# A change to a kernel

A Trainium2 kernel in raw Bass. Each change is traced through the code before it is run; then its result is given, and at the end why.

## The inputs

From the reference program:

~~~python
kernel_name = 'mk_flamingo_gated_d1_seqx_r2_9a48d0'
~~~

The reference program's inputs, by name, type and shape:

~~~text
x: float32 [16, 224, 512]
ctx_1024: float32 [16, 750, 512]
g_xattn: float32 [1]
g_ffn: float32 [1]
L0_ffn_gate_w: float32 [512, 8]
L0_ffn_w1: float32 [8, 512, 256]
L0_ffn_w2: float32 [8, 256, 512]
L0_ffn_w3: float32 [8, 512, 256]
~~~

## The kernel

This version passes the check below. Parts that the changes do not touch are left out, as marked.

~~~python
import concourse.bass as bass
from concourse import mybir
from contextlib import ExitStack
import numpy as np
F32 = mybir.dt.float32
F16 = mybir.dt.float16
I32 = mybir.dt.int32
U32 = mybir.dt.uint32
ALU = mybir.AluOpType
ACT = mybir.ActivationFunctionType
AX = mybir.AxisListType
B, S, D = 16, 224, 512
C = 750
E, HID, TOPK = 8, 256, 2
# ... lines 15 to 17 left out
TOP = 15
BIAS, MANT = 127, 23
# ... lines 20 to 23 left out
P = 128
TT = S // 2
CR, NC = 125, 6
NQ = NC // 2
CS = CR + 1
CM = CR // 16 * 16
KD = D // P
KH = HID // P
EB = T // P
TRASH = E * EB
NB = (T * TOPK) // P + E - 1
PEEL = 3
AHEAD = 3
PEEL2 = 27
APART = 3
MAPPED = 12 * S * TOPK
NBM = NB + AHEAD
# ... lines 41 to 43 left out
def hold(eng, sem, value):
    eng.wait_ge(sem, value)
    eng.nop(nofuse=True)
def later(i, n):
    return not isinstance(i, int) or i >= n
class Seq:
    def __init__(self, eng, sem, base=0):
        self.eng, self.sem, self.base, self.n = eng, sem, base, 0
    def done(self, ins):
        self.n += 1
        return ins.then_inc(self.sem, 1)
    def hold(self):
        hold(self.eng, self.sem, self.base + self.n)
    def settle(self):
        self.eng.wait_ge(self.sem, self.base + self.n)
def build(nc, x, ctx, g_xattn, g_ffn, gate_w, w1, w2, w3, out):
    xf_dram = nc.dram_tensor("xf_rows", (T + P, D), F32).ap()
    table = nc.dram_tensor("route_table", ((TRASH + 1) * P, 2), I32).ap()
    st = ExitStack()
    with st:
        def sb(name, shape, dt=F32):
            return st.enter_context(nc.sbuf_tensor(name, shape, dt))
        def ps(name, shape, dt=F32):
            return st.enter_context(nc.psum_tensor(name, shape, dt))
        def sem(name):
# ... lines 69 to 82 stand in the diff
        ident = sb("ident", [P, P])
        ident16 = sb("ident16", [P, P], F16)
        lower = sb("lower", [TT, TT], F16)
        ones = sb("ones", [P, P])
# ... lines 87 to 93 left out
        g_tanh = sb("g_tanh", [P, 2])
        ctx_raw = sb("ctx_raw", [P, NC, D])
# ... lines 96 to 102 stand in the diff
        exp_f = sb("exp_f", [P, 2])
        exp_i = exp_f[:, 1:2].bitcast(I32)
        w_exp = sb("w_exp", [P, 2])
        w_exp_i = w_exp[:, 1:2].bitcast(I32)
# ... lines 107 to 114 left out
        xn = sb("xn", [TT, 2, D])
# ... lines 116 to 141 left out
        route = [sb(f"route{u}", [TT, 2, TOPK, 2], I32) for u in range(2)]
        gap = xn[0:1, 1, 0:E]
        cnt_i = xn[0:1, 1, E:2 * E].bitcast(I32)
        sums = xn[0:1, 1, 2 * E:2 * E + 4 * (E // 2 + E + 1)].rearrange("p (n c) -> p n c", n=4)
# ... lines 146 to 153 stand in the diff
        words = [b[:, :].bitcast(I32) for b in ctxT_buf]
        init_i = words[1][:, 0:TRASH + 1]
        init_t = words[1][:, 512:512 + 2 * (TRASH + 1)].rearrange("p (n c) -> p n c", c=2)
        zeros = words[1][:, 1024:1024 + D].bitcast(F32)
        xg = [ctx_raw[:, a, :] for a in range(AHEAD)]
        y_sb = [ctx_raw[:, AHEAD + u, :] for u in range(2)]
        xgT = [[ctxT_buf[u][:, h * KD * P:(h + 1) * KD * P] for h in range(2)] for u in range(2)]
        sg, hh = (words[u][:, 1024:1024 + HID].bitcast(F32) for u in range(2))
        hhT = [ctxT_buf[0][:, 4096 + h * KH * P:4096 + (h + 1) * KH * P] for h in range(2)]
        bank = [ps(f"bank{n}", [P, 512]) for n in range(8)]
# ... lines 164 to 170 stand in the diff
        consts = sem("consts")
        pool_seq = sem("pool_seq")
# ... lines 173 to 176 left out
        ctx_loaded = [sem(f"ctx_loaded{q}") for q in range(NQ)]
        ctx_sum_ready, ctx_tot_made, ctx_gsum_ready, ctx_scaled, all_scaled = (sem(n) for n in ("ctx_sum_ready", "ctx_tot_made", "ctx_gsum_ready", "ctx_scaled", "all_scaled"))
# ... lines 179 to 186 stand in the diff
        xn_ready = sem("xn_ready")
        small_made, small_ready = sem("small_made"), sem("small_ready")
# ... lines 189 to 196 left out
        blocks_numbered = sem("blocks_numbered")
# ... lines 198 to 201 left out
        gathered = [sem(f"gathered{a}") for a in range(AHEAD)]
        xgT_made, xgT_ready = sem("xgT_made"), sem("xgT_ready")
        xgT_high, hhT_high = sem("xgT_high"), sem("hhT_high")
        up_made, sg_ready, hh_ready = sem("up_made"), sem("sg_ready"), sem("hh_ready")
# ... lines 206 to 246 stand in the diff
            with eng.Fori(0, (NB - PEEL2) // RING) as it:
                for b in range(PEEL2, PEEL2 + RING):
                    body(it * RING + b, b % RING, it + b // RING, lambda d, b=b: it * (RING // 2) + (b + d) // 2)
        block = st.enter_context(nc.Block())
        @block.sync
        def _(sp):
            def load_x(i, u):
                sp.dma_start(x_sb[u][:, :, :], x[bass.ds(i * S, S), :].rearrange("(p t) d -> p t d", p=TT)).then_inc(x_loaded[u], 16)
            def load_ctx(i, q):
                rows = ctx[bass.ds(i * C, C), :].rearrange("(p c) d -> p c d", c=NC)
# ... lines 257 to 266 stand in the diff
                load_ctx(0, q)
            load_x(1, 1)
            sp.wait_ge(consts, 1)
            sp.dma_start(table.rearrange("(p n) c -> p n c", p=P), init_t[:, :, :]).then_inc(table_ready, 16)
            sp.dma_start(out[T:T + P, :], zeros).then_inc(table_ready, 16)
            sp.dma_start(xf_dram[T:T + P, :], zeros).then_inc(table_ready, 16)
# ... lines 273 to 279 stand in the diff
            def store_norm(j):
                sp.wait_ge(xf_ready, j * 2 + 2)
                sp.dma_start(xf_dram[bass.ds(j * S, S), :].rearrange("(p t) d -> p t d", p=TT), xf[:, :, :]).then_inc(xf_stored, 16)
            def step(i, u, h, load_two=True):
                if later(i, 1):
                    store_rows(i - 1)
                    load_x(i + 1, 1 - u)
                if load_two:
# ... lines 288 to 312 stand in the diff
                sp.wait_ge(routed[v], 16 * MAPPED // (2 * TT))
            sp.wait_ge(x2_stored, 16 * MAPPED // (TOPK * S))
            sp.wait_ge(xf_stored, 16 * MAPPED // (TOPK * S))
            sp.nop().then_inc(phase2, 1)
            def load_meta(b, n, half):
                if not (isinstance(b, int) and b < RING):
                    sp.wait_ge(added[n % 2], half * 16 - (RING // 2 - 1) * 16)
                row = sp.value_load(bmap[0:1, 1, bass.ds(b, 1)], min_val=0, max_val=TRASH)
                sp.dma_start(meta[n][:, :], table[bass.ds(row * P, P), :]).then_inc(meta_loaded[n], 16)
# ... lines 322 to 330 left out
            sp.wait_ge(x2_stored, 16 * B)
            sp.wait_ge(xf_stored, 16 * B)
            sp.wait_ge(map_ready, 2)
            for v in range(2):
                sp.wait_ge(routed[v], 16 * 2 * TOPK * B // 2)
            sp.nop().then_inc(phase2, 1)
# ... lines 337 to 343 left out
            for u in range(2):
                sp.wait_ge(added[u], 16 * len(range(u, NB, 2)))
        @block.gpsimd
        def _(pool):
# ... lines 348 to 362 left out
            seq.hold()
            seq.done(g.affine_select(out=lower[:, :], in_=lower[:, :], compare_op=ALU.is_gt, fill=0.0, base=0, pattern=[[1, TT]], channel_multiplier=-1))
            seq.done(g.memset(euler[:, :], float(np.e)))
            seq.done(g.memset(R[:, :, :], 0.0))
# ... lines 367 to 374 stand in the diff
                seq.hold()
                g.tensor_tensor(rstd[:, at:at + 2], ve[:, at:at + 2], neg_half[:, at:at + 2], ALU.pow).then_inc(out_ready, 1)
            def scale_from(gmax, inv, s, bits=0):
                seq.done(g.tensor_scalar(exp_i, gmax.bitcast(I32), 0.5 ** (MANT + 1), None, ALU.mult))
# ... lines 379 to 386 left out
            def context_scale(i):
                hold(pool, ctx_gsum_ready, i + 1)
# ... lines 389 to 394 stand in the diff
                    ins = g.tensor_tensor(ex[:, :, :].rearrange("p t e -> p (t e)"), euler[:, :], dl[:, :, :].rearrange("p t e -> p (t e)"), ALU.pow)
# ... lines 396 to 418 left out
            def step(i, u, h):
                two = not isinstance(i, int) or i + 2 < B
                context_scale(i + 1)
# ... lines 422 to 429 stand in the diff
                if later(i, 2):
# ... lines 431 to 437 stand in the diff
            def gather(b, n, lap):
                hold(pool, meta_loaded[n], lap * 16 + 16)
                src = xf_dram[0:MAPPED // TOPK, :] if isinstance(b, int) and b < PEEL2 else xf_dram
                g.indirect_dma_start(out=xg[n % AHEAD], out_offset=None, in_=src,
                                     in_offset=bass.IndirectOffsetOnAxis(ap=meta[n][:, 0:1], axis=0)).then_inc(gathered[n % AHEAD], 16)
            def scatter(b, n):
# ... lines 444 to 449 left out
                g.indirect_dma_start(out=out, out_offset=bass.IndirectOffsetOnAxis(ap=meta[n][:, 0:1], axis=0),
                                     in_=y_sb[n % 2], in_offset=None, compute_op=ALU.add).then_inc(added[n % 2], 16)
# ... lines 452 to 480 left out
            for a in range(AHEAD):
                pool.wait_ge(gathered[a], 16 * len(range(a, NBM, AHEAD)))
# ... lines 483 to 485 left out
        def _(act):
            a = nc.scalar
            def ctx_squares(i, q):
                act.wait_ge(ctx_loaded[q], i * 32 + 32)
                if later(i, 1) or q:
                    act.wait_ge(ctx_sum_ready, i * NQ + q)
# ... lines 492 to 504 stand in the diff
                a.activation(weight_at(kind, e, 0), raw(n, kind), ACT.Square, accum_out=w_sum[:, :]).then_inc(w_sum_ready, 1)
            def ctx_tot_out(i):
                act.wait_ge(ctx_tot_made, i + 1)
# ... lines 508 to 520 stand in the diff
                    act.wait_ge(attn_part, i * NQ - NQ)
                c = slice(2 * q, 2 * q + 2)
                a.activation(ctx_part[u][0][:, c, :], ctx_raw[0:CR, c, :], ACT.Copy, scale=ctx_s[u][0:CR, q:q + 1].bitcast(F32)).then_inc(ctx_high, 1)
            def ctxT_out(i, u, c):
                act.wait_ge(ctxT_made, i * NC + c + 1)
                a.activation(ctxT[u][:, :, c * CS:c * CS + CR], T_half[c % 2], ACT.Copy).then_inc(ctxT_ready, 1)
            def gelu(i, u, q):
                n, m = i * NQ + q, (u + q) % 2
                act.wait_ge(h_made, n + 1)
                if q == 0:
                    act.wait_ge(factors_ready, i + 1)
                if later(i, 1) or q == 2:
                    act.wait_ge(a_split, n - 1)
                a.activation(a_f[m][:, :], H_ps[m][0:CR, 0:2 * S], ACT.Gelu_apprx_tanh, scale=h_s[u][0:CR, q:q + 1]).then_inc(a_ready, 1)
                act.wait_ge(a_ready, n + 1)
                if later(i, 1):
                    act.wait_ge(attn_part, n + 1 - NQ)
                a.activation(a_part[0][:, 2 * q:2 * q + 2, :].rearrange("p c s -> p (c s)"), a_f[m][:, :], ACT.Copy, scale=a_s[u][0:CR, q:q + 1]).then_inc(a_high, 1)
            def xfT_out(idx, t, src=X_ps):
                act.wait_ge(small_made, idx + 1)
                a.activation(xfT[:, t, :, :], src[:, 0:KD * TT].rearrange("p (k r) -> p k r", k=KD), ACT.Copy).then_inc(small_ready, 1)
            def xnT_high(idx, u, t, bank=X_ps):
                act.wait_ge(small_made, idx + 1)
# ... lines 544 to 550 stand in the diff
            act.wait_ge(g_loaded, 32)
# ... lines 552 to 567 left out
            def step(i, u, h):
# ... lines 569 to 571 left out
                if not later(i, 1):
# ... lines 573 to 581 left out
                    ctx_high_part(1, 1, 1)
# ... lines 583 to 639 stand in the diff
            def rows_high(b, u):
                act.wait_ge(xgT_made, b + 1)
                a.activation(xgT[u][0], T_ps[u][:, :], ACT.Copy, scale=2.0 ** X_BITS).then_inc(xgT_high, 1)
            def hid_high(b):
                act.wait_ge(hhT_made, b + 1)
                a.activation(hhT[0], bank[6][:, 0:KH * P], ACT.Copy).then_inc(hhT_high, 1)
            rows_high(0, 0)
            def y_out(b, u, half):
# ... lines 648 to 650 left out
                a.activation(y_sb[u], O_ps[u][:, :], ACT.Copy, scale=cols[u][:, 1:2]).then_inc(y_ready, 1)
            def step2(b, n, lap, half):
# ... lines 653 to 660 left out
                a.activation(sg, H_ps[u][:, 0:HID], ACT.Silu, scale=cols[u][:, 0:1]).then_inc(sg_ready, 1)
# ... lines 662 to 669 left out
        def _(dve):
            v = nc.vector
            seq = Seq(dve, dve_seq)
            def start_table():
# ... lines 674 to 676 left out
                v.tensor_scalar(init_t[:, :, 0], init_i, float(T), None, ALU.add).then_inc(consts, 1)
# ... lines 678 to 686 left out
            def context_factors(i, u):
                dve.wait_ge(ctx_scaled, i * NQ + NQ)
# ... lines 689 to 695 left out
            def context_low(i, u, q):
                dve.wait_ge(ctx_high, i * NQ + q + 1)
                c = slice(2 * q, 2 * q + 2)
                v.scalar_tensor_tensor(ctx_part[u][1][:, c, :], ctx_raw[0:CR, c, :], ctx_s[u][0:CR, q:q + 1].bitcast(F32), ctx_part[u][0][:, c, :],
                                       ALU.mult, ALU.subtract).then_inc(ctx_split, 1)
            def a_low(i, u, q):
                m = (u + q) % 2
                dve.wait_ge(a_high, i * NQ + q + 1)
                c = slice(2 * q, 2 * q + 2)
                high, low = (a_part[h][:, c, :].rearrange("p c s -> p (c s)") for h in range(2))
                v.scalar_tensor_tensor(low, a_f[m][:, :], a_s[u][0:CR, q:q + 1], high, ALU.mult, ALU.subtract).then_inc(a_split, 1)
# ... lines 707 to 716 left out
            def xnT_low(i, idx, u, t, bank=X_ps):
                dve.wait_ge(xn_high, i * 2 + t + 1)
                src = bank[:, 0:KD * TT].rearrange("p (k r) -> p k r", k=KD)
                high, low = (xnT[u][:, h, :, t * TT:(t + 1) * TT] for h in range(2))
                v.scalar_tensor_tensor(low, src, 2.0 ** X_BITS, high, ALU.mult, ALU.subtract).then_inc(small_ready, 1)
# ... lines 722 to 727 left out
            def stats2(j):
                dve.wait_ge(x2_ready, j * 2 + 2)
                norm_stats(x2, mv2, mv2_ready)
            def norm2(j):
# ... lines 732 to 736 left out
                for t in range(2):
                    v.tensor_scalar(xf[:, t, :], x2[:, t, :], mv2[:, t, 0:1], rstd[:, 2 + t:3 + t], ALU.subtract, ALU.mult).then_inc(xf_ready, 1)
            def route_top(j):
# ... lines 740 to 749 left out
                v.tensor_tensor(dl[:, :, :], mx[:, :, :], mx[:, :, 0:1].to_broadcast([TT, 2, E]), ALU.subtract).then_inc(dl_ready, 1)
# ... lines 751 to 758 left out
                v.tensor_tensor(R[:, 1, :], R[:, 0, :], M[:, 0, :], ALU.add).then_inc(mask_ready, 1)
            def route_scores(j, u):
# ... lines 761 to 769 left out
                v.tensor_scalar(tok[:, :], tok[:, :], float(S), None, ALU.add).then_inc(route_ready, 1)
            def route_pos(j, u, hj):
                if later(j, 2):
                    dve.wait_ge(routed[u], hj * (16 * 2 * TOPK))
                dve.wait_ge(rank_made, j + 1)
                seq.done(v.tensor_tensor(R[:, 0, :], R[:, 1, :], M[:, 1, :], ALU.add))
                v.tensor_tensor(pos_e[:, :, :], rk_ps.rearrange("p (t e) -> p t e", t=2),
                                ebase[:, :].rearrange("p (o e) -> p o e", o=1).to_broadcast([TT, 2, E]), ALU.add).then_inc(pos_read, 1)
                dve.wait_ge(pos_read, j + 1)
                seq.settle()
                for k in range(TOPK):
                    seq.done(v.tensor_tensor(pos_o[:, :, k, :], pos_e[:, :, :], oh[:, :, k, :], ALU.mult))
                seq.settle()
                seq.done(v.reduce_sum(pos_f[:, :], pos_o[:, :, :, :].rearrange("p t k e -> p (t k) e"), AX.X))
                seq.settle()
                seq.done(v.tensor_copy(pos_i[u][:, :], pos_f[:, :]))
            def weight_scale(n, kind, e):
                dve.wait_ge(w_gsum_ready, n + 1)
                seq.done(v.tensor_scalar(w_exp_i, w_gsum[:, :].bitcast(I32), 0.5 ** (MANT + 1), None, ALU.mult))
# ... lines 789 to 804 stand in the diff
            context_low(0, 0, 0)
            xnT_low(0, 0, 0, 0)
            xnT_low(0, 1, 0, 1, L_ps)
# ... lines 808 to 811 left out
            def step(i, u, h):
# ... lines 813 to 857 stand in the diff
            nblk, first = sums[:, 0, E // 2 + 1:], sums[:, 3, E // 2:]
# ... lines 859 to 876 left out
            def first_map():
                dve.wait_ge(blocks_numbered, 2)
# ... lines 879 to 901 left out
            def rest_rows():
# ... lines 903 to 905 left out
                seq.done(v.tensor_scalar(bmap[:, 1, PEEL2:NBM], m_r[:, 0:rest], float(TRASH), None, ALU.add))
                write_map(PEEL2, rest, 1)
                one(v.tensor_tensor(m_same[:, 0:rest], m_same[:, 0:rest], m_t[:, 0:rest], ALU.mult))
# ... lines 909 to 926 stand in the diff
            Qe = Q[:, :].rearrange("p (e c) -> p e c", c=3)
            dve.wait_ge(w_split, 3 * E)
            seq.done(v.tensor_scalar(Qe[:, :, 0], inv[:, 0, :], 2.0 ** -X_BITS, None, ALU.mult))
# ... lines 930 to 959 left out
            def rows_low(b, u):
                dve.wait_ge(xgT_high, b + 1)
                v.scalar_tensor_tensor(xgT[u][1], T_ps[u][:, :], 2.0 ** X_BITS, xgT[u][0], ALU.mult, ALU.subtract).then_inc(xgT_ready, 1)
            def hid_low(b):
                dve.wait_ge(hhT_high, b + 1)
                v.tensor_tensor(hhT[1], bank[6][:, 0:KH * P], hhT[0], ALU.subtract).then_inc(hhT_ready, 1)
            rows_low(0, 0)
            def step2(b, n, lap, half):
# ... lines 968 to 973 left out
                v.tensor_copy(cols[u][:, 2:3], Q[:, bass.ds(e * 3 + 2, 1)]).then_inc(cols_ready, 1)
# ... lines 975 to 981 left out
                v.scalar_tensor_tensor(hh, H_ps[u][:, HID:2 * HID], cols[u][:, 2:3], sg, ALU.mult, ALU.mult).then_inc(hh_ready, 1)
# ... lines 983 to 987 left out
        def _(pe):
            t_ = nc.tensor
            pe.wait_ge(pool_seq, POOL_IDENT)
            def trans_ctx(i, u, c):
                n = i * NC + c
                pe.wait_ge(ctx_split, i * NQ + c // 2 + 1)
                if later(i, 1) or c >= 2:
                    pe.wait_ge(ctxT_ready, n - 1)
                if c == (0 if later(i, 1) else 2):
                    pe.wait_ge(ctx_gsum_ready, i + 1)
                for h in range(2):
                    for k in range(KD):
                        ins = t_.transpose(T_half[c % 2][:, h * KD + k, :], ctx_part[u][h][:, c, k * P:(k + 1) * P], ident16[0:CR, 0:CR])
                ins.then_inc(ctxT_made, 1)
            def ctx_total(i):
# ... lines 1003 to 1016 stand in the diff
                for k in range(KD):
                    ins = t_.transpose(bank[:, k * TT:(k + 1) * TT], src[:, k * P:(k + 1) * P], ident[0:TT, 0:TT])
                ins.then_inc(small_made, 1)
            def scores(i, u, q):
# ... lines 1021 to 1023 left out
                pe.wait_ge(ctxT_ready, i * NC + 2 * q + 2)
                if later(i, 1) or q == 2:
                    pe.wait_ge(a_ready, n - 1)
# ... lines 1027 to 1031 left out
            def attend(i, u, q, halves=(0, 1)):
                if 0 in halves:
                    pe.wait_ge(a_split, i * NQ + q + 1)
                    if q == 0 and later(i, 1):
                        pe.wait_ge(x2_ready, i * 2)
                for c in (2 * q + half for half in halves):
                    for t in range(2):
                        for ha, hc in PARTS:
                            ins = t_.matmul(O_ps[t][0:TT, :], a_part[ha][:, c, t * TT:(t + 1) * TT], ctx_part[u][hc][:, c, :],
                                            start=c == 0 and (ha, hc) == PARTS[0], stop=c == NC - 1 and (ha, hc) == PARTS[-1])
                if 1 in halves:
                    ins.then_inc(attn_part, 1)
            def rows_norm2(j, idx, t):
                pe.wait_ge(xf_ready, j * 2 + t + 1)
                small_trans(idx, xf[:, t, :])
# ... lines 1047 to 1056 stand in the diff
            def logits(j):
                pe.wait_ge(small_ready, 4 * B if isinstance(j, int) and j == B - 1 else j * 4 + 6)
# ... lines 1059 to 1064 left out
            def rank(j):
# ... lines 1066 to 1069 left out
                t_.matmul(rk_ps, ones16[:, 0:TT], R[:, :, :].rearrange("p t e -> p (t e)"), start=False, stop=True).then_inc(rank_made, 1)
# ... lines 1071 to 1077 left out
            def step(i, u, h):
                w = 1 - u
                scores(i, u, 0)
                if not later(i, 1):
                    for c in range(2, NC):
# ... lines 1083 to 1120 stand in the diff
            def last_step(i, u, h):
# ... lines 1122 to 1137 stand in the diff
            def trans_rows(b, n, lap):
                u, a = n % 2, n % AHEAD
                pe.wait_ge(gathered[a], lap * (16 * RING // AHEAD) + 16 * (n // AHEAD + 1))
# ... lines 1141 to 1154 left out
            def up(b, u, e, first2):
# ... lines 1156 to 1158 left out
                for m, (k, part) in enumerate((k, part) for k in range(KD) for part in PARTS):
                    rows = xgT[u][part[0]][:, k * P:(k + 1) * P]
# ... lines 1161 to 1163 left out
            def down(b, u, e, first2):
                pe.wait_ge(hhT_ready, b + 1)
                pe.wait_ge(*((x2_ready, 2 * B) if first2 else (y_ready, b - 1)))
                for m, (k, part) in enumerate((k, part) for k in range(KH) for part in PARTS):
                    rows = hhT[part[0]][:, k * P:(k + 1) * P]
# ... lines 1169 to 1184 left out
            def step2(b, n, lap, half):
                u = n % 2
                if isinstance(b, int) and b == 0:
                    trans_rows(1, 1, 0)
                    loaded[0] = expert(0)
                    pe.wait_ge(w_split, 3 * E)
# ... lines 1191 to 1201 left out
                    if b == PEEL2 - 1:
                        pe.wait_ge(map_ready, 2)
# ... lines 1204 to 1211 stand in the diff
def kernel(**inputs):
    import concourse.bacc as _bacc
# ... lines 1214 to 1226 left out
~~~

## The check

Each version is built for the chip and then run in the instruction-level simulator with its race detector on. The run must end, and the outputs must be finite and agree with the reference within bounds. A version can fail by a data race, a semaphore race, a deadlock, NaN or inf, wrong values, a read of memory that it has not written, or a refusal by the build. The simulator fills memory that was never written with NaN and refuses most reads of bytes that still belong to an earlier tile.

## Change 1, to the kernel above

~~~diff
--- before.py
+++ after.py
@@ -69,14 +69,14 @@
             return st.enter_context(nc.semaphore(name))
         w13 = sb("w13", [P, E * KD * 2 * 2 * HID], F16)
         w2s = sb("w2s", [P, E * KH * 2 * D], F16)
-        w_raw = sb("w_raw", [P, KD * HID])
+        w_raw = [sb(f"w_raw{u}", [P, KD * HID]) for u in range(2)]
         w_sum = sb("w_sum", [P, 1])
         w_gsum = sb("w_gsum", [P, 1])
-        w_s = sb("w_s", [P, 1], I32)
-        w_si = sb("w_si", [P, 1], I32)
+        w_scales = sb("w_scales", [P, 4], I32)
+        w_s, w_si = ([w_scales[:, 2 * k + u:2 * k + u + 1] for u in range(2)] for k in range(2))
         w_inv = sb("w_inv", [P, 3, E], I32)
         w1_s = sb("w1_s", [P, E])
-        q_tmp = w_raw[:, 0:2 * E].rearrange("p (n e) -> p n e", n=2)
+        q_tmp = w_raw[0][:, 0:2 * E].rearrange("p (n e) -> p n e", n=2)
         Q = sb("Q", [P, E * 3])
         cols = [sb(f"cols{u}", [P, 3]) for u in range(2)]
         gate = sb("gate", [P, KD, E])
@@ -96,7 +96,6 @@
         ctx_part = [[sb(f"ctx_part{u}{h}", [CR, NC, D], F16) for h in range(2)] for u in range(2)]
         ctxT_buf = [sb(f"ctxT{u}", [P, 2 * KD * NC * CS], F16) for u in range(2)]
         ctxT = [b[:, :].rearrange("p (g c) -> p g c", g=2 * KD) for b in ctxT_buf]
-        squares = sb("squares", [P, KD * HID], F16)
         ctx_sum = sb("ctx_sum", [P, NQ])
         ctx_gsum = sb("ctx_gsum", [P, NQ])
         ctx_max = sb("ctx_max", [P, 1])
@@ -146,8 +145,8 @@
         taken = xn[0:1, 1, 128:128 + E]
         m_e, m_r, m_t, m_same = (xn[0:1, 0, n * NBM:(n + 1) * NBM] for n in range(4))
         bmap = sb("bmap", [1, 3, NBM], I32)
-        bidx, landed_at = sb("bidx", [1, NBM]), sb("landed_at", [1, NBM + 2])
-        cnt_mapped, mapped, m_base = sb("cnt_mapped", [1, E]), sb("mapped", [1, E + 1]), sb("m_base", [1, 1])
+        bidx, landed_at, mapped, m_base = (xn[0:1, 0, lo:lo + n] for lo, n in ((4 * NBM, NBM), (5 * NBM, NBM + 2), (6 * NBM + 2, E + 1), (6 * NBM + E + 3, 1)))
+        cnt_mapped = sb("cnt_mapped", [1, E])
         meta_all = sb("meta", [P, RING, 2], I32)
         meta = [meta_all[:, n, :] for n in range(RING)]
         score = [meta[n][:, 1:2].bitcast(F32) for n in range(RING)]
@@ -164,7 +163,7 @@
         T_ps, H_ps, O_ps, X_ps, L_ps = bank[0:2], bank[2:4], bank[4:6], bank[6], bank[7]
         T_half = [t[:, :].bitcast(F16)[:, 0:2 * KD * CS].rearrange("p (g c) -> p g c", g=2 * KD)[:, :, 0:CR] for t in T_ps]
         spare = KD * CS
-        ctx_tot, w_tot = T_ps[0][:, spare:spare + NQ], [t[:, spare + NQ:spare + NQ + 1] for t in T_ps]
+        ctx_tot, w_tot = T_ps[0][:, spare:spare + NQ], L_ps[:, 144:145]
         lg_ps, rk_ps = L_ps[0:TT, 0:2 * E], L_ps[0:TT, 64:64 + 2 * E]
         cnt_ps = L_ps[:, 128:128 + E]
         g_loaded, gate_loaded = sem("g_loaded"), sem("gate_loaded")
@@ -179,8 +178,8 @@
         factors_ready = sem("factors_ready")
         ctx_high, ctx_split = sem("ctx_high"), sem("ctx_split")
         a_high, a_split, xn_high = sem("a_high"), sem("a_split"), sem("xn_high")
-        w_last_loaded = sem("w_last_loaded")
-        w_loaded, w_sum_ready, w_tot_made, w_gsum_ready, w_scaled = (sem(n) for n in ("w_loaded", "w_sum_ready", "w_tot_made", "w_gsum_ready", "w_scaled"))
+        w_loaded = [sem(f"w_loaded{u}") for u in range(2)]
+        w_sum_ready, w_tot_made, w_gsum_ready, w_scaled = (sem(n) for n in ("w_sum_ready", "w_tot_made", "w_gsum_ready", "w_scaled"))
         w_high, w_split, cols_ready = (sem(n) for n in ("w_high", "w_split", "cols_ready"))
         ctxT_made, ctxT_ready = sem("ctxT_made"), sem("ctxT_ready")
         h_made, a_ready, attn_part = sem("h_made"), sem("a_ready"), sem("attn_part")
@@ -206,41 +205,25 @@
         hhT_made, hhT_ready = sem("hhT_made"), sem("hhT_ready")
         y_made, y_ready = sem("y_made"), sem("y_ready")
         added = [sem(f"added{u}") for u in range(2)]
-        def batches(eng, body, seq=None, steps=0, tail=3):
-            for i in range(PEEL):
-                body(i, i % 2, i // 2)
-            pairs = (B - tail - PEEL) // 2
-            with eng.Fori(0, pairs) as it:
-                if seq:
-                    total, seq.base, seq.n = seq.base + seq.n, it * steps + (seq.base + seq.n), 0
-                body(it * 2 + PEEL, PEEL % 2, it + PEEL // 2)
-                body(it * 2 + (PEEL + 1), (PEEL + 1) % 2, it + (PEEL + 1) // 2)
-                if seq:
-                    assert seq.n == steps, seq.n
-            if seq:
-                seq.base, seq.n = total + pairs * steps, 0
-            for i in range(B - tail, B - 1):
+        def batches(eng, body):
+            for i in range(B - 1):
                 body(i, i % 2, i // 2)
         def raw(n, kind):
-            src = ctx_raw[:, AHEAD:AHEAD + 2, :].rearrange("p a d -> p (a d)") if isinstance(n, int) and n == 3 * E - 1 else w_raw[:, :]
-            return src.rearrange("p (k n) -> p k n", k=(KD, KD, KH)[kind])
+            return w_raw[n % 2][:, :].rearrange("p (k n) -> p k n", k=(KD, KD, KH)[kind])
+        def matrix(n):
+            return n, (n - 1) % 3 if n else 2, (n - 1) // 3 if n else E - 1
         def weight_at(kind, e, part):
             if kind == 2:
                 return w2s[:, bass.ds(e * (KH * 2 * D), KH * 2 * D)].rearrange("p (k h n) -> p k h n", k=KH, h=2)[:, :, part, :]
             return w13[:, bass.ds(e * (KD * 4 * HID), KD * 4 * HID)].rearrange("p (k h n) -> p k h n", k=KD, h=2)[:, :, part, kind * HID:(kind + 1) * HID]
-        def first_matrix(body, i, u, h):
-            if not later(i, 1):
-                body(0, 2, E - 1)
-            elif u:
-                body(h * 3 + 1, 0, h)
-            else:
-                body(h * 3, 2, h - 1)
-        def second_matrix(body, i, u, h):
+        def own_matrix(body, i, u, h):
+            body(*matrix(3 * h + u))
+        def split_begin(body, i, u, h):
             if u:
-                body(h * 3 + 2, 1, h)
-        def late_matrix(body, i, u, h):
-            if not u and later(i, 2):
-                body(h * 3 - 1, 1, h - 1)
+                body(*matrix(3 * h + 2))
+        def split_end(body, i, u, h):
+            if not u and i >= 2:
+                body(*matrix(3 * h - 1))
         def blocks(eng, body):
             for b in range(PEEL2):
                 body(b, b % RING, b // RING, lambda d, b=b: (b + d) // 2)
@@ -257,10 +240,10 @@
                 for p in (slice(0, CM), slice(CM, CR)):
                     sp.dma_start(ctx_raw[p, 2 * q:2 * q + 2, :], rows[p, 2 * q:2 * q + 2, :]).then_inc(ctx_loaded[q], 16)
             def load_weight(n, kind, e):
-                if later(n, 1):
-                    sp.wait_ge(w_split, n)
+                if later(n, 2):
+                    sp.wait_ge(w_split, n - 1)
                 src, rows, k = ((w1, D, KD), (w3, D, KD), (w2, HID, KH))[kind]
-                sp.dma_start(w_raw[:, :].rearrange("p (k n) -> p k n", k=k), src[bass.ds(e * rows, rows), :].rearrange("(k p) n -> p k n", p=P)).then_inc(w_loaded, 16)
+                sp.dma_start(raw(n, kind), src[bass.ds(e * rows, rows), :].rearrange("(k p) n -> p k n", p=P)).then_inc(w_loaded[n % 2], 16)
             load_ctx(0, 0)
             load_x(0, 0)
             for q in range(1, NQ):
@@ -273,7 +256,8 @@
             for q in range(NQ):
                 sp.wait_ge(ctx_split, q + 1)
                 load_ctx(1, q)
-            first_matrix(load_weight, 0, 0, 0)
+            for n in range(2):
+                load_weight(*matrix(n))
             def store_rows(j):
                 sp.wait_ge(x2_ready, j * 2 + 2)
                 sp.dma_start(out[bass.ds(j * S, S), :].rearrange("(p t) d -> p t d", p=TT), x2[:, :, :]).then_inc(x2_stored, 16)
@@ -288,25 +272,16 @@
                     for q in range(NQ - 1):
                         sp.wait_ge(ctx_split, i * NQ + (NQ + q + 1))
                         load_ctx(i + 2, q)
-                if not u and later(i, 1):
-                    first_matrix(load_weight, i, u, h)
                 if later(i, 1):
                     store_norm(i - 1)
                 if load_two:
                     sp.wait_ge(ctx_split, i * NQ + 2 * NQ)
                     load_ctx(i + 2, NQ - 1)
-                second_matrix(load_weight, i, u, h)
-                if not u:
-                    first_matrix(load_weight, i + 1, 1 - u, h)
-            for i in range(PEEL):
-                step(i, i % 2, i // 2)
-            with sp.Fori(0, (B - 3 - PEEL) // 2) as it:
-                step(it * 2 + PEEL, PEEL % 2, it + PEEL // 2)
-                step(it * 2 + (PEEL + 1), (PEEL + 1) % 2, it + (PEEL + 1) // 2)
-            for i in range(B - 3, B - 1):
+                for n in ((3 * h + 3,) if u else (3 * h + 1, 3 * h + 2)):
+                    if n >= 2:
+                        load_weight(*matrix(n))
+            for i in range(B - 1):
                 step(i, i % 2, i // 2, i + 2 < B)
-            sp.wait_ge(ctx_split, B * NQ)
-            sp.dma_start(raw(3 * E - 1, 1), w3[bass.ds((E - 1) * D, D), :].rearrange("(k p) n -> p k n", p=P)).then_inc(w_last_loaded, 16)
             store_rows(B - 2)
             sp.wait_ge(map_ready, 1)
             for v in range(2):
@@ -367,8 +342,6 @@
             seq.done(g.iota(iota_e[:, :], pattern=[[1, E]], base=0, channel_multiplier=0, allow_small_or_imprecise_dtypes=True))
             seq.done(g.iota(ebase[:, :], pattern=[[T, E]], base=0, channel_multiplier=0, allow_small_or_imprecise_dtypes=True))
             seq.done(g.iota(tok[:, :], pattern=[[1, 2]], base=0, channel_multiplier=2, allow_small_or_imprecise_dtypes=True))
-            g.iota(bidx[:, :], pattern=[[1, NBM]], base=0, channel_multiplier=0, allow_small_or_imprecise_dtypes=True).then_inc(blocks_numbered, 1)
-            g.iota(landed_at[:, :], pattern=[[16, NBM // 2 + 1], [0, 2]], base=0, channel_multiplier=0, allow_small_or_imprecise_dtypes=True).then_inc(blocks_numbered, 1)
             def inv_std(mv, at, ready, out_ready, n):
                 hold(pool, ready, n)
                 seq.done(g.tensor_scalar(ve[:, at:at + 2], mv[:, :, 1], EPS, None, ALU.add))
@@ -389,6 +362,11 @@
                 seq.done(g.tensor_scalar(ctx_max[:, :], ctx_gsum[:, 0:1], ctx_gsum[:, 1:2], ctx_gsum[:, 2:3], ALU.max, ALU.max))
                 seq.hold()
                 scale_from(ctx_max[:, :], all_inv[:, :], all_s[:, :], A_BITS).then_inc(all_scaled, 1)
+            def weight_low(n, kind, e):
+                hold(pool, w_high, n + 1)
+                part = [weight_at(kind, e, h) for h in range(2)]
+                g.scalar_tensor_tensor(part[1], raw(n, kind), w_s[n % 2][:, :].bitcast(F32), part[0],
+                                       ALU.mult, ALU.subtract).then_inc(w_split, 1)
             def exps(j, halves=(0, 1)):
                 hold(pool, dl_ready, j + 1)
                 if len(halves) == 2:
@@ -422,8 +400,10 @@
                 if later(i, 1):
                     inv_std(mv2, 2, mv2_ready, rstd2_ready, i)
                 inv_std(mv1, 0, mv1_ready, rstd1_ready, i + 2)
+                split_end(weight_low, i, u, h)
                 if later(i, 3):
                     send_routes(i - 3, 1 - u)
+                own_matrix(weight_low, i, u, h)
                 if two:
                     rows_scale(i + 2, u, 0)
                     rows_scale(i + 2, u, 1)
@@ -431,7 +411,12 @@
                     exps(i - 2)
                 if two:
                     rows_scale(i + 2, u, 2)
-            batches(pool, step, seq, POOL_STEPS)
+            batches(pool, step)
+            pool.wait_ge(small_made, B * 4 - 4)
+            for n in (3 * E - 2, 3 * E - 1):
+                weight_low(*matrix(n))
+            g.iota(bidx[:, :], pattern=[[1, NBM]], base=0, channel_multiplier=0, allow_small_or_imprecise_dtypes=True).then_inc(blocks_numbered, 1)
+            g.iota(landed_at[:, :], pattern=[[16, NBM // 2 + 1], [0, 2]], base=0, channel_multiplier=0, allow_small_or_imprecise_dtypes=True).then_inc(blocks_numbered, 1)
             inv_std(mv2, 2, mv2_ready, rstd2_ready, B - 1)
             send_routes(B - 4, 0, (0, 1))
             pool.wait_ge(phase2, 1)
@@ -492,13 +477,12 @@
                 if later(i, 1):
                     act.wait_ge(ctx_scaled, i * NQ - NQ + q + 1)
                     act.wait_ge(ctx_tot_made, i)
-                a.activation(squares[0:CR, :].rearrange("p (c d) -> p c d", c=2), ctx_raw[0:CR, 2 * q:2 * q + 2, :], ACT.Square,
+                if later(i, 2):
+                    act.wait_ge(attn_part, (i - 2) * NQ + q + 1)
+                a.activation(ctx_part[i % 2][1][:, 2 * q:2 * q + 2, :], ctx_raw[0:CR, 2 * q:2 * q + 2, :], ACT.Square,
                              accum_out=ctx_sum[0:CR, q:q + 1]).then_inc(ctx_sum_ready, 1)
             def weight_squares(n, kind, e):
-                if isinstance(n, int) and n == 3 * E - 1:
-                    act.wait_ge(w_last_loaded, 16)
-                else:
-                    act.wait_ge(w_loaded, n * 16 + 16)
+                act.wait_ge(w_loaded[n % 2], n // 2 * 16 + 16)
                 if later(n, 1):
                     act.wait_ge(w_sum_ready, n)
                     act.wait_ge(w_tot_made, n)
@@ -508,13 +492,11 @@
                 if later(i, 1):
                     act.wait_ge(all_scaled, i)
                 a.activation(ctx_gsum[:, :], ctx_tot, ACT.Copy).then_inc(ctx_gsum_ready, 1)
-            def weight_tot_out(n, kind, e, b=0):
+            def weight_tot_out(n, kind, e):
                 act.wait_ge(w_tot_made, n + 1)
                 if later(n, 1):
                     act.wait_ge(w_scaled, n)
-                a.activation(w_gsum[:, :], w_tot[b], ACT.Copy).then_inc(w_gsum_ready, 1)
-            def late_tot_out(n, kind, e):
-                weight_tot_out(n, kind, e, 1)
+                a.activation(w_gsum[:, :], w_tot, ACT.Copy).then_inc(w_gsum_ready, 1)
             def ctx_high_part(i, u, q):
                 act.wait_ge(ctx_scaled, i * NQ + q + 1)
                 if q == 0 and later(i, 2):
@@ -544,7 +526,7 @@
                 a.activation(xnT[u][:, 0, :, t * TT:(t + 1) * TT], bank[:, 0:KD * TT].rearrange("p (k r) -> p k r", k=KD), ACT.Copy, scale=2.0 ** X_BITS).then_inc(xn_high, 1)
             def weight_high(n, kind, e):
                 hold(act, w_scaled, n + 1)
-                a.activation(weight_at(kind, e, 0), raw(n, kind), ACT.Copy, scale=w_s[:, :].bitcast(F32)).then_inc(w_high, 1)
+                a.activation(weight_at(kind, e, 0), raw(n, kind), ACT.Copy, scale=w_s[n % 2][:, :].bitcast(F32)).then_inc(w_high, 1)
             for n, g in enumerate((g_xattn, g_ffn)):
                 a.dma_start(g_raw[:, n:n + 1], g.rearrange("(a n) -> a n", a=1).to_broadcast([P, 1])).then_inc(g_loaded, 16)
             a.dma_start(gate[:, :, :], gate_w.rearrange("(k p) e -> p k e", p=P)).then_inc(gate_loaded, 16)
@@ -583,57 +565,48 @@
                     act.wait_ge(table_ready, 48)
                 else:
                     ctx_tot_out(i + 1)
-                    late_matrix(late_tot_out, i, u, h)
                     ctx_high_part(i + 1, w, 0)
-                    late_matrix(weight_high, i, u, h)
                     ctx_high_part(i + 1, w, 1)
                     gelu(i, u, 1)
+                split_end(weight_tot_out, i, u, h)
                 ctx_high_part(i + 1, w, 2)
+                own_matrix(weight_squares, i, u, h)
+                split_end(weight_high, i, u, h)
                 ctxT_out(i + 1, w, 0)
                 ctxT_out(i + 1, w, 1)
-                if u:
-                    first_matrix(weight_squares, i, u, h)
+                own_matrix(weight_tot_out, i, u, h)
+                gelu(i, u, 2)
                 if later(i, 1):
                     xfT_out(i * 4, 0)
-                gelu(i, u, 2)
+                own_matrix(weight_high, i, u, h)
+                split_begin(weight_squares, i, u, h)
                 if later(i, 1):
                     xfT_out(i * 4 + 1, 1)
-                if u:
-                    first_matrix(weight_tot_out, i, u, h)
                 ctxT_out(i + 1, w, 2)
                 xnT_high(i * 4 + 2, w, 0)
-                if not u:
-                    first_matrix(weight_squares, i, u, h)
                 ctxT_out(i + 1, w, 3)
-                if u:
-                    first_matrix(weight_high, i, u, h)
                 if two:
                     ctx_squares(i + 2, 0)
                 xnT_high(i * 4 + 3, w, 1)
                 if two:
                     ctx_squares(i + 2, 1)
-                if not u:
-                    first_matrix(weight_tot_out, i, u, h)
                 ctxT_out(i + 1, w, 4)
                 if two:
                     ctx_squares(i + 2, 2)
                 ctxT_out(i + 1, w, 5)
-                if not u:
-                    first_matrix(weight_high, i, u, h)
-                second_matrix(weight_squares, i, u, h)
             batches(act, step)
             def last_step(i, u, h):
                 gelu(i, u, 0)
+                own_matrix(weight_squares, i, u, h)
                 gelu(i, u, 1)
-                first_matrix(weight_squares, i, u, h)
-                first_matrix(weight_tot_out, i, u, h)
-                second_matrix(weight_squares, i, u, h)
-                first_matrix(weight_high, i, u, h)
+                own_matrix(weight_tot_out, i, u, h)
+                split_begin(weight_squares, i, u, h)
+                own_matrix(weight_high, i, u, h)
+                split_begin(weight_tot_out, i, u, h)
                 gelu(i, u, 2)
                 xfT_out(i * 4, 0)
-                second_matrix(late_tot_out, i, u, h)
+                split_begin(weight_high, i, u, h)
                 xfT_out(i * 4 + 1, 1)
-                second_matrix(weight_high, i, u, h)
             last_step(B - 1, 1, (B - 1) // 2)
             act.wait_ge(a_ready, B * NQ)
             a.activation(g_raw[:, 0:1], g_raw[:, 1:2], ACT.Silu).then_inc(tables_loaded, 1)
@@ -789,16 +762,12 @@
                 seq.settle()
                 seq.done(v.tensor_scalar(w_exp[:, 0:1], w_exp_i, float(ROOT), float(1 << MANT), ALU.add, ALU.mult))
                 seq.settle()
-                seq.done(v.tensor_scalar(w_si[:, :], w_exp[:, 0:1], float((TOP - 1) << MANT), None, ALU.subtract))
-                v.tensor_scalar(w_s[:, :], w_exp[:, 0:1], -1.0, float((2 * BIAS + TOP - 1) << MANT), ALU.mult, ALU.add).then_inc(w_scaled, 1)
-            def weight_low(n, kind, e):
-                dve.wait_ge(w_high, n + 1)
-                seq.done(v.tensor_copy(w_inv[:, kind, bass.ds(e, 1)], w_si[:, :]))
+                seq.done(v.tensor_scalar(w_si[n % 2][:, :], w_exp[:, 0:1], float((TOP - 1) << MANT), None, ALU.subtract))
+                v.tensor_scalar(w_s[n % 2][:, :], w_exp[:, 0:1], -1.0, float((2 * BIAS + TOP - 1) << MANT), ALU.mult, ALU.add).then_inc(w_scaled, 1)
+            def weight_inv(n, kind, e):
+                seq.done(v.tensor_copy(w_inv[:, kind, bass.ds(e, 1)], w_si[n % 2][:, :]))
                 if kind == 0:
-                    seq.done(v.tensor_copy(w1_s[:, bass.ds(e, 1)], w_s[:, :].bitcast(F32)))
-                part = [weight_at(kind, e, h) for h in range(2)]
-                v.scalar_tensor_tensor(part[1], raw(n, kind), w_s[:, :].bitcast(F32), part[0],
-                                       ALU.mult, ALU.subtract).then_inc(w_split, 1)
+                    seq.done(v.tensor_copy(w1_s[:, bass.ds(e, 1)], w_s[n % 2][:, :].bitcast(F32)))
             stats1(0, 0, 16)
             start_table()
             norm1(0, 0)
@@ -813,45 +782,37 @@
                 j, w = i - 1, 1 - u
                 if later(i, 1):
                     residual(j, w)
-                if not u and later(i, 1):
+                if later(i, 3):
+                    route_pos(i - 3, w, (i - 3) // 2)
+                if later(i, 1):
                     stats2(j)
                 a_low(i, u, 0)
                 if not later(i, 1):
                     a_low(i, u, 1)
-                late_matrix(weight_scale, i, u, h)
-                if u:
-                    stats2(j)
                 context_low(i + 1, w, 0)
                 if later(i, 1):
                     context_factors(i + 1, w)
                 if later(i, 3):
                     route_scores(i - 3, w)
-                context_low(i + 1, w, 1)
-                late_matrix(weight_low, i, u, h)
                 if later(i, 1):
                     a_low(i, u, 1)
                     norm2(j)
+                split_end(weight_scale, i, u, h)
+                context_low(i + 1, w, 1)
                 stats1(i + 1, w, (h + u) * 16 + 16)
+                split_end(weight_inv, i, u, h)
                 context_low(i + 1, w, 2)
+                own_matrix(weight_scale, i, u, h)
                 a_low(i, u, 2)
                 if not later(i, 1):
                     context_factors(i + 1, w)
-                if u:
-                    first_matrix(weight_scale, i, u, h)
                 norm1(i + 1, w)
-                xnT_low(i + 1, i * 4 + 2, w, 0)
-                if u:
-                    first_matrix(weight_low, i, u, h)
                 if later(i, 2):
                     route_top(i - 2)
+                xnT_low(i + 1, i * 4 + 2, w, 0)
+                own_matrix(weight_inv, i, u, h)
                 xnT_low(i + 1, i * 4 + 3, w, 1)
-                if not u:
-                    first_matrix(weight_scale, i, u, h)
-                if later(i, 2):
-                    route_pos(i - 2, u, h - 1)
-                if not u:
-                    first_matrix(weight_low, i, u, h)
-            batches(dve, step, seq, DVE_STEPS)
+            batches(dve, step)
             def one(ins):
                 seq.done(ins)
                 seq.settle()
@@ -909,18 +870,19 @@
                 land_map(PEEL2, rest)
             def last_step(i, u, h):
                 residual(i - 1, 1 - u)
+                route_pos(i - 3, 1 - u, (i - 3) // 2)
                 a_low(i, u, 0)
                 stats2(i - 1)
                 first_map()
-                first_matrix(weight_scale, i, u, h)
+                own_matrix(weight_scale, i, u, h)
                 a_low(i, u, 1)
                 norm2(i - 1)
+                own_matrix(weight_inv, i, u, h)
                 route_scores(i - 3, 1 - u)
-                first_matrix(weight_low, i, u, h)
+                split_begin(weight_scale, i, u, h)
+                a_low(i, u, 2)
                 route_top(i - 2)
-                a_low(i, u, 2)
-                second_matrix(weight_scale, i, u, h)
-                second_matrix(weight_low, i, u, h)
+                split_begin(weight_inv, i, u, h)
             last_step(B - 1, 1, (B - 1) // 2)
             seq.settle()
             inv = w_inv[:, :, :].bitcast(F32)
@@ -1003,14 +965,11 @@
                 pe.wait_ge(ctx_sum_ready, i * NQ + NQ)
                 pe.wait_ge(ctxT_ready, i * NC - 1 if later(i, 1) else 1)
                 t_.matmul(ctx_tot, ones[:, :], ctx_sum[:, :], start=True, stop=True).then_inc(ctx_tot_made, 1)
-            def weight_total(n, kind, e, b=0):
+            def weight_total(n, kind, e):
                 pe.wait_ge(w_sum_ready, n + 1)
-                t_.matmul(w_tot[b], ones[:, :], w_sum[:, :], start=True, stop=True).then_inc(w_tot_made, 1)
-            def late_total(n, kind, e):
-                pe.wait_ge(ctxT_ready, (e * 2 + 3) * NC)
-                weight_total(n, kind, e, 1)
-            def total_taken(n, kind, e):
-                pe.wait_ge(w_gsum_ready, n + 1)
+                if later(n, 1):
+                    pe.wait_ge(w_gsum_ready, n)
+                t_.matmul(w_tot, ones[:, :], w_sum[:, :], start=True, stop=True).then_inc(w_tot_made, 1)
             def small_trans(idx, src, bank=X_ps):
                 if later(idx, 2):
                     pe.wait_ge(small_ready, idx)
@@ -1047,10 +1006,6 @@
             def rows_norm1(i, idx, t, bank=X_ps):
                 pe.wait_ge(xn_ready, i * 2 + t + 1)
                 small_trans(idx, xn[:, t, :], bank)
-            def keep_running(i, m):
-                pe.wait_ge(a_ready, i * NQ + NQ - 1)
-                for _ in range(24):
-                    t_.matmul(H_ps[m][:, 0:P], ident16[:, :], ident16[:, :], start=True, stop=True)
             def counts(j):
                 pe.wait_ge(pos_read, j)
                 t_.matmul(cnt_ps, ones16[:, :], R[:, 0, :], start=True, stop=True).then_inc(counts_made, 1)
@@ -1083,38 +1038,32 @@
                         trans_ctx(0, 0, c)
                 if later(i, 1):
                     ctx_total(i + 1)
-                    late_matrix(late_total, i, u, h)
                 scores(i, u, 1)
-                if isinstance(i, int) and (i - 2) * S * TOPK == MAPPED:
+                if (i - 2) * S * TOPK == MAPPED:
                     counts(i - 2)
                 if later(i, 2):
                     logits(i - 2)
+                split_end(weight_total, i, u, h)
                 attend(i, u, 0)
                 if not later(i, 1):
                     ctx_total(1)
-                late_matrix(total_taken, i, u, h)
                 trans_ctx(i + 1, w, 0)
                 trans_ctx(i + 1, w, 1)
                 scores(i, u, 2)
+                own_matrix(weight_total, i, u, h)
                 if later(i, 1):
                     rows_norm2(i - 1, i * 4, 0)
                 attend(i, u, 1)
                 if later(i, 1):
                     rows_norm2(i - 1, i * 4 + 1, 1)
                 trans_ctx(i + 1, w, 2)
-                if u:
-                    first_matrix(weight_total, i, u, h)
+                rows_norm1(i + 1, i * 4 + 2, 0)
                 trans_ctx(i + 1, w, 3)
-                rows_norm1(i + 1, i * 4 + 2, 0)
                 attend(i, u, 2, (0,))
                 rows_norm1(i + 1, i * 4 + 3, 1)
                 attend(i, u, 2, (1,))
                 trans_ctx(i + 1, w, 4)
-                if not u:
-                    first_matrix(weight_total, i, u, h)
                 trans_ctx(i + 1, w, 5)
-                if u:
-                    keep_running(i, w)
                 if later(i, 2):
                     rank(i - 2)
             batches(pe, step)
@@ -1122,16 +1071,15 @@
                 scores(i, u, 0)
                 scores(i, u, 1)
                 logits(i - 2)
-                pe.wait_ge(ctxT_ready, B * NC)
+                own_matrix(weight_total, i, u, h)
                 attend(i, u, 0)
-                first_matrix(weight_total, i, u, h)
                 scores(i, u, 2)
                 rows_norm2(i - 1, i * 4, 0)
-                weight_total(3 * E - 1, 1, E - 1, 1)
+                split_begin(weight_total, i, u, h)
                 attend(i, u, 1)
                 rows_norm2(i - 1, i * 4 + 1, 1)
+                attend(i, u, 2)
                 rank(i - 2)
-                attend(i, u, 2)
             last_step(B - 1, 1, (B - 1) // 2)
             pe.wait_ge(map_ready, 1)
             pe.wait_ge(w_gsum_ready, 3 * E)
@@ -1204,8 +1152,6 @@
             blocks(pe, step2)
             trans_hid(NB - 1)
             down(NB - 1, (NB - 1) % 2, expert(NB - 1), False)
-DVE_STEPS = 63
-POOL_STEPS = 30
 POOL_IDENT = 6
 POOL_START = 17
 _INS = ['x', 'ctx_1024', 'g_xattn', 'g_ffn', 'L0_ffn_gate_w', 'L0_ffn_w1', 'L0_ffn_w2', 'L0_ffn_w3']
~~~

### Trace

1. The hunks, in order.
   - Allocation: `w_raw` becomes two [128, 1024] fp32 buffers. `w_s` and `w_si` become column pairs of `w_scales`. `squares` goes.
   - `bidx`, `landed_at`, `mapped` and `m_base` become views of `xn[0:1, 0, ...]`.
   - `w_tot` moves from the T banks to `L_ps[:, 144:145]` (bank 7).
   - Semaphores: `w_loaded` becomes a pair and `w_last_loaded` goes.
   - Helpers: `batches` is unrolled. `matrix`, `own_matrix`, `split_begin` and `split_end` are new.
   - SP: weights load two deep.
   - Pool: takes over `weight_low`. Both iotas move after `batches`, behind a `small_made` wait and the last two `weight_low` calls.
   - ACT: squares go to `ctx_part[..][1]`; the weight order is new.
   - DVE: `weight_inv` replaces `weight_low`, `route_pos` moves one step later, and `last_step` is reordered.
   - PE: `weight_total` waits for `w_gsum_ready`. `late_total`, `total_taken` and `keep_running` go.

2. Space. Per partition: `w_raw` +4096 bytes, `squares` -2048, the four moved rows -264, -272, -36 and -4, `w_scales` +8. That is about +1.5 KiB. The total cannot be formed because allocations are left out.

3. Matrix numbering. `matrix(0)` is (0, 2, 7), `matrix(1)` is (1, 0, 0), and `matrix(23)` is (23, 1, 7). Own matrices are `3*h + u`: step 0 gives 0, step 1 gives 1, step 14 gives 21, step 15 gives 22. Split ones: step 1 begins 2 and step 2 ends `3*1-1` = 2. Step 13 begins 20 and step 14 ends 20. Step 15 begins 23. All 24 appear once, in rising order.

4. Loads. Matrices 0 and 1 load before the steps. Step 0 loads 2, waiting `w_split` 1, so matrix 0 has been split and buffer 0 is free. Step 1 loads 3 behind `w_split` 2. Step 7 (h = 3) loads 12 behind 11. Step 14 loads 22 and 23 behind 21 and 22; own matrix 21 is split by Pool in step 14, giving 22. For `w_loaded[n % 2]`, n = 22 wants 11*16+16 = 192, which is twelve even loads. For reuse of buffer 0 by matrix 2, does n - 1 suffice? `w_split` 1 follows `w_high` 1, so both readers are done. Closed.

5. `w_s[n % 2]` reuse. `weight_scale(n)` overwrites the column of n-2 and waits `w_gsum_ready` n+1. That follows `weight_squares(n)` on `w_loaded`, and that load waited `w_split` n-1. Pool has therefore finished with the column of n-2. `w_si` is read by `weight_inv(n-2)` earlier on DVE; for n = 22 or 23 this also precedes in program order, with `seq.settle()` waits inside `weight_scale`. Nothing printed contradicts it.

6. Squares into `ctx_part[i%2][1]`. Is batch i-2 still being read? Step i issues `ctx_squares(i + 2, q)` behind `attn_part >= i*NQ + q + 1`, so attend of that chunk is complete, and the transposes of that chunk preceded it on PE. On PE, `attend(i, u, 2, (1,))` precedes `trans_ctx(i+1, w, 4)`, and ACT takes `ctxT_out` 4 between its squares for q = 1 and q = 2; there is no cycle. DVE's later overwrite waits `ctx_high`, whose chain runs through `ctx_sum_ready`, PE and Pool. Closed.

7. Bank 7. The Trainium skill's PSUM page says two engines in one bank and quadrant collide even at different columns. In step i, PE issues `logits(i-2)` and then the weight totals, while DVE reads the logits in `route_top(i-2)`. DVE first runs `own_matrix(weight_scale)`, which waits `w_gsum_ready` n+1, after both PE's total and ACT's read. `split_end` also precedes `route_top`. `rank(i-2)` comes last on PE, and `route_pos(i-2)` follows `residual` in the next DVE step. Whether `logits` waits for `pos_read` is in left-out lines 1059 to 1064. A group cut by `start=True` would need a total inside `logits` or `rank`; the calls stand between them.

8. The moved rows. T = 3584 gives NB = 56 + 7 = 63 and NBM = 66. `bidx` is 264:330, `landed_at` 330:398, `mapped` 398:407, `m_base` 407:408, all within 512 and past `m_same` (ends at 264). The iota for `landed_at` makes 34*2 = 68 elements, as its view has. The iotas must follow the last PE read of `xn`: `pool.wait_ge(small_made, B * 4 - 4)` is 60, and step 14's `rows_norm1(15, 59, 1)` brings the count to 60. The bytes are safe.

9. Progress of those iotas. Pool after `batches`:
   `pool.wait_ge(small_made, B * 4 - 4)`
   `for n in (3 * E - 2, 3 * E - 1): weight_low(*matrix(n))`
   then the two `g.iota(...).then_inc(blocks_numbered, 1)`.
   The loop takes n = 22 and n = 23. `weight_low(22)` opens with `hold(pool, w_high, n + 1)`, so `w_high >= 23`. Pool's instruction stream stops there, and the iotas are not issued before it passes.

10. Who raises `w_high` to 23? ACT's `weight_high(22)`, in `last_step` as `own_matrix(weight_high, ...)`, after `hold(act, w_scaled, n + 1)`, which is `w_scaled >= 23`. Earlier matrices 0 to 21 give only 22 increments of either semaphore. Step 14 handles 20 and 21, nothing more.

11. Who raises `w_scaled` to 23? DVE's `weight_scale(22)`. In the DVE `last_step` the order is `residual`, `route_pos`, `a_low(i, u, 0)`, `stats2(i - 1)`, `first_map()`, and only then `own_matrix(weight_scale, i, u, h)`. `first_map` begins with `dve.wait_ge(blocks_numbered, 2)`.

12. Could `blocks_numbered` already be 2? The two iotas that raised it stood at Pool's start and are removed there. The only printed increments are the two after `weight_low(23)`. So DVE waits for Pool's iotas, Pool for ACT's `w_high` 23, ACT for DVE's `w_scaled` 23, and DVE has not reached it. In the old order the iotas ran before any batch, so `first_map` ahead of `weight_scale` was harmless. The cycle does not depend on timing.

13. Is the point reached? DVE's earlier waits in `last_step` need Pool's step 14 and PE's and ACT's attention for batches 14 and 15. ACT runs `gelu(15, 1, 0)` and `weight_squares(22)`, with matrix 22 loaded in step 14. None of them needs the missing value earlier. PE's `weight_total(22)` and ACT's `weight_tot_out(22)` also complete, and then ACT stops in `weight_high(22)`.

14. Remaining places. `counts(12)` at step 14 waits `pos_read` 12, raised by `route_pos(11)` near the head of DVE step 14, where `R[:, 0, :]` holds batches 0 to 11 as MAPPED asks. `q_tmp` on `w_raw[0]` is reached only after the `w_split` 3*E wait. Removing `keep_running` takes away matmuls into H whose results are not used.

15. Weighing. The three-engine cycle over `blocks_numbered`, `w_high` and `w_scaled` is certain on every schedule. The open points, the space total and the unseen wait in `logits`, are only possible. The forecast is a hang in the last batch: DVE in `first_map`, Pool in `weight_low(22)`, ACT in `weight_high(22)`.

Verdict before the run: it deadlocks (chance of passing: 4 in 100).

### Result

The version was refused by the build.

~~~text
ValueError: I-1488: Engine Pool is invalid for TensorScalarPtr instruction. Must be DVE. A scalar_tensor_tensor runs only on the Vector engine (DVE), and the compiler refuses the program. Use nc.vector.scalar_tensor_tensor
  line 210, in batches: body(i, i % 2, i // 2)
  line 406, in step: own_matrix(weight_low, i, u, h)
  line 220, in own_matrix: body(*matrix(3 * h + u))
  line 368, in weight_low: g.scalar_tensor_tensor(part[1], raw(n, kind), w_s[n % 2][:, :].bitcast(F32), part[0],
~~~

## Trying a fix

The build refuses `g.scalar_tensor_tensor` in `weight_low`, reached through `own_matrix` in Pool's `step`: that instruction runs only on the Vector engine. The change moved it to Pool unchanged. A repair that keeps the split on Pool needs two accepted instructions: scale `w_raw` in place, wait, then subtract. Pool already runs `tensor_scalar` with pointer scalars in `context_scale`.

The cycle of steps 9 to 12 lies behind the refusal. A second one follows: `norm2(14)` needs Pool's `inv_std(..., B - 1)`, placed after `weight_low(23)`, which needs the DVE scale issued after `norm2(14)`. Here both iotas and `inv_std` are to go ahead of these splits. Finally, `weight_inv` lost its `w_high` wait; in `last_step` nothing printed orders its read of `w_s[0]` after the write.

~~~diff
--- before.py
+++ after.py
@@ -366,6 +366,7 @@
                 hold(pool, w_high, n + 1)
                 part = [weight_at(kind, e, h) for h in range(2)]
-                g.scalar_tensor_tensor(part[1], raw(n, kind), w_s[n % 2][:, :].bitcast(F32), part[0],
-                                       ALU.mult, ALU.subtract).then_inc(w_split, 1)
+                seq.done(g.tensor_scalar(raw(n, kind), raw(n, kind), w_s[n % 2][:, :].bitcast(F32), None, ALU.mult))
+                seq.hold()
+                g.tensor_tensor(part[1], raw(n, kind), part[0], ALU.subtract).then_inc(w_split, 1)
             def exps(j, halves=(0, 1)):
                 hold(pool, dl_ready, j + 1)
@@ -414,9 +415,9 @@
             batches(pool, step)
             pool.wait_ge(small_made, B * 4 - 4)
-            for n in (3 * E - 2, 3 * E - 1):
-                weight_low(*matrix(n))
             g.iota(bidx[:, :], pattern=[[1, NBM]], base=0, channel_multiplier=0, allow_small_or_imprecise_dtypes=True).then_inc(blocks_numbered, 1)
             g.iota(landed_at[:, :], pattern=[[16, NBM // 2 + 1], [0, 2]], base=0, channel_multiplier=0, allow_small_or_imprecise_dtypes=True).then_inc(blocks_numbered, 1)
             inv_std(mv2, 2, mv2_ready, rstd2_ready, B - 1)
+            for n in (3 * E - 2, 3 * E - 1):
+                weight_low(*matrix(n))
             send_routes(B - 4, 0, (0, 1))
             pool.wait_ge(phase2, 1)
@@ -766,4 +767,6 @@
                 v.tensor_scalar(w_s[n % 2][:, :], w_exp[:, 0:1], -1.0, float((2 * BIAS + TOP - 1) << MANT), ALU.mult, ALU.add).then_inc(w_scaled, 1)
             def weight_inv(n, kind, e):
+                dve.wait_ge(w_scaled, n + 1)
+                seq.settle()
                 seq.done(v.tensor_copy(w_inv[:, kind, bass.ds(e, 1)], w_si[n % 2][:, :]))
                 if kind == 0:
~~~

Both replacement operations should be legal on Pool, and the in-place product is safe because `w_high` shows ACT's read done and the reload waits for `w_split`. The new tail breaks both cycles, since `mv2_ready` 15 comes before `first_map`. The added DVE waits are on increments already issued. Remaining risks are Pool's mixed fp32 and fp16 subtraction, a hidden dependence on Pool's sequence count, the space total, and unseen accesses to bank 7. A pass is somewhat more likely than not. Chance of passing: 62 in 100.

The patched version passed the check.

The run confirms that Pool accepts the scaling and the subtraction and that the patched version ends with correct values; it was not run on a chip. The patch cures the fault. It gives up the fused instruction and the unscaled `w_raw`. No run tested the reordered tail or the `weight_inv` waits alone. The wait in `norm2` is left out, though its `rstd` read is printed. The split could also stand on DVE.

## Why change 1 failed

What decides the case is which engine may run an instruction, and the rule comes from the builder's message. Semaphores and order play no part, because the refusal comes while the kernel is traced in Python order, at matrix `3*0+0` = 0 in Pool's step 0. Before the change the same arithmetic stood on DVE, and that protected it.

On a chip. The build refuses this version, so no program exists and nothing reaches a chip.

The trace in hindsight. Step 1 noted "Pool: takes over `weight_low`" and no later step asked whether Pool accepts the instruction. Step 9 treated it as able to run. The printed code gave cause to doubt: every other printed `scalar_tensor_tensor` is on `v`, while Pool's printed arithmetic uses `tensor_scalar` and `tensor_tensor`. That is a hint; the rule itself is in the message.

Steps 9 to 12 hold, but their cycle lies behind the refusal and was not run. Step 15 and the verdict, which forecast a hang in the last batch, are therefore wrong about how this version fails. In the patched version both iotas precede `weight_low(22)`, so `first_map` no longer depends on matrix 22.

The trace did not ask about `inv_std(..., B - 1)`, which also stood behind `weight_low(23)`. `norm2(14)` reads the `rstd` columns that it writes, and DVE issues `weight_scale(23)` only after `norm2(14)`. The patched version moves it ahead as well.

Step 5 missed a read. `weight_inv(22)` has kind 0 and copies `w_s` on DVE, with no printed wait for `w_scaled`. Whether left-out lines of `norm2` ordered it is not known, and no run tested it alone. The patched version waits for `w_scaled` there.

To carry over. When a change moves an instruction from one engine to another, check first that the new engine accepts that instruction at all, before tracing semaphores. Here `scalar_tensor_tensor` is accepted on DVE only.
